# A change to a kernel

A Trainium2 kernel in Tile. Each change is traced through the code before it is run; then its result is given, and at the end why.

## The inputs

From the reference program:

~~~python
kernel_name = 'mk_perceiver_d2_seqx_r4_b8f390'
~~~

The reference program's inputs, by name, type and shape:

~~~text
x: float32 [16, 64, 256]
ctx_1024: float32 [16, 1601, 256]
mask_BxS_ik1: int32 [16, 64]
L0_xattn_Wq: float32 [256, 256]
L0_xattn_bq: float32 [256]
L0_xattn_Wk: float32 [256, 256]
L0_xattn_bk: float32 [256]
L0_xattn_Wv: float32 [256, 256]
L0_xattn_bv: float32 [256]
L0_xattn_Wfc: float32 [256, 256]
L0_xattn_bfc: float32 [256]
L0_attn_W_DQ: float32 [128, 16]
L0_attn_W_UQ: float32 [16, 128]
L0_attn_W_DKV: float32 [256, 16]
L0_attn_W_UKV: float32 [32, 256]
L0_attn_W_QR: float32 [64, 16]
L0_attn_W_KR: float32 [64, 16]
L0_attn_W_O: float32 [16, 16]
L0_attn_q_norm_w: float32 [16]
L0_attn_k_norm_w: float32 [16]
L0_ffn_tile_sigs: float32 [8, 32]
L0_ffn_W: float32 [8, 256, 256]
L0_ffn_b: float32 [8, 256]
L1_xattn_Wq: float32 [256, 256]
L1_xattn_bq: float32 [256]
L1_xattn_Wk: float32 [256, 256]
L1_xattn_bk: float32 [256]
L1_xattn_Wv: float32 [256, 256]
L1_xattn_bv: float32 [256]
L1_attn_W_in: float32 [2056, 256]
L1_attn_conv_w: float32 [512, 1, 4]
L1_attn_conv_b: float32 [512]
L1_attn_A_log: float32 [8, 64]
L1_attn_D: float32 [8]
L1_attn_dt_bias: float32 [8]
L1_attn_W_out: float32 [256, 512]
L1_ffn_gate_w: float32 [64, 256]
L1_ffn_gate_bias: float32 [64]
L1_ffn_We_gate: float32 [64, 256, 128]
L1_ffn_We_up: float32 [64, 256, 128]
L1_ffn_We_down: float32 [64, 128, 256]
L1_ffn_Ws_gate: float32 [256, 128]
L1_ffn_Ws_up: float32 [256, 128]
L1_ffn_Ws_down: float32 [128, 256]
~~~

## The kernel

This version passes the check below. Parts that the changes do not touch are left out, as marked.

~~~python
import math
from contextlib import ExitStack
import numpy as np
import concourse.bass as bass
import concourse.tile as tile
from concourse import mybir
from concourse._compat import with_exitstack
F32 = mybir.dt.float32
I32 = mybir.dt.int32
U32 = mybir.dt.uint32
AF = mybir.ActivationFunctionType
ALU = mybir.AluOpType
AX = mybir.AxisListType
PSUM = bass.MemoryType.PSUM
P = 128
B, S, D = 16, 64, 256
NTOK = B * S
NG = NTOK // P
SK = 1601
KC = 12
KMAIN = KC * P
KREM = SK - KMAIN
H, HD = 16, 16
NT_FFN = 8
# ... lines 25 to 27 left out
E, F, TOPK = 64, 128, 8
# ... lines 29 to 34 left out
_COLS = {}
def _layout(parts):
    at = 0
    for name, width in parts:
        _COLS[name] = (at, width)
        at += width
    return at
NCONST = _layout(
# ... lines 43 to 49 stand in the diff
        ("rev", 8),
        ("pe", 128),
        ("nsel", 2),
        ("kmat", (NL + 1) * 128),
        ("lvl", NL * 64),
        ("before", 128),
        ("ones", 128),
        ("base", 64),
    ]
)
NCONST1 = _COLS["kmat"][0]
def _constants():
    c = np.zeros((P, NCONST), np.float32)
    def put(name, a):
        at, width = _COLS[name]
        c[: a.shape[0], at : at + width] = a.reshape(a.shape[0], width)
# ... lines 66 to 72 stand in the diff
    put("tri", np.broadcast_to((g[None, :] < g[:, None])[None], (P, 8, 8)))
    put("rev", np.broadcast_to((8 - g)[None], (P, 8)))
    pos = np.arange(S, dtype=np.float32)[:, None]
    div = np.exp(np.arange(0, 32, 2, dtype=np.float32) * np.float32(-math.log(10000.0) / 32))
    ang = (pos * div).astype(np.float32)
    pe = np.zeros((S, 32), np.float32)
    pe[:, 0::2] = np.sin(ang)
    pe[:, 1::2] = np.cos(ang)
    put("pe", np.concatenate([pe.T, pe.T], axis=1))
    km = np.zeros((P, NL + 1, P), np.float32)
    lv = np.zeros((P, NL, 64), np.float32)
    for lev in range(NL):
# ... lines 85 to 91 left out
        right = np.array([t for t in range(P) if t % (2 * h) >= h])
        lv[:, lev, :] = (i[:, None] // (2 * h) == right[None, :] // (2 * h)) & (i[:, None] % (2 * h) < h)
    km[:, NL, :] = np.eye(P)
    put("kmat", km)
    put("lvl", lv)
    put("before", (i[:, None] < i[None, :]))
    put("ones", np.ones((P, P)))
    put("base", np.broadcast_to(NOSLOT - CAP * np.arange(E)[None, :], (P, E)))
    put("nsel", (i[:, None] // 64 == np.arange(2)[None, :]))
    return c
def _bc(ap, axis, n):
    v = ap.unsqueeze(axis)
    shape = list(v.shape)
    shape[axis] = n
    return v.to_broadcast(shape)
@with_exitstack
def perceiver_kernel(ctx: ExitStack, tc: tile.TileContext, a: dict, consts: bass.AP, out: bass.AP):
    nc = tc.nc
    V, A, G, T = nc.vector, nc.scalar, nc.gpsimd, nc.tensor
    cst = ctx.enter_context(tc.tile_pool(name="cst", bufs=1))
    small = ctx.enter_context(tc.tile_pool(name="small", bufs=4))
    work = ctx.enter_context(tc.tile_pool(name="work", bufs=2))
    ct = cst.tile([P, NCONST1], F32, name="ct")
    nc.sync.dma_start(out=ct, in_=consts[:, 0:NCONST1])
    def const(name, rows=P):
        at, width = _COLS[name]
        return ct[:rows, at : at + width]
    def const2(name):
        at, width = _COLS[name]
        return ct2[:, at - NCONST1 : at - NCONST1 + width]
    ident = const("ident")
    dram = ctx.enter_context(tc.tile_pool(name="dram", bufs=1, space=bass.MemoryType.DRAM))
    xbuf = dram.tile([NSLOT, D], F32, name="xbuf")
    ybuf = dram.tile([NSLOT, D], F32, name="ybuf")
    x = cst.tile([P, NG, D], F32, name="x")
    nc.scalar.dma_start(out=x, in_=a["x"].rearrange("b s d -> (b s) d").rearrange("(g p) d -> p g d", p=P))
    neghalf = cst.tile([P, 32], F32, name="neghalf")
    G.memset(neghalf, -0.5)
    ones = cst.tile([1, P], F32, name="ones")
    G.memset(ones, 1.0)
    zero = cst.tile([P, P], F32, name="zero")
    G.memset(zero, 0.0)
    xbuf0 = xbuf.rearrange("(p n) (c d) -> p (n c) d", p=P, c=2)
    def clear(lo, hi):
        nc.sync.dma_start(out=xbuf0[:, 2 * lo : 2 * hi, :], in_=_bc(zero, 1, 2 * (hi - lo)))
    flip = [0]
    def evac(dst, src):
        flip[0] ^= 1
        if flip[0]:
            V.tensor_copy(dst, src)
        else:
            A.copy(dst, src)
    def layernorm(src, name, xn=None):
        st = small.tile([P, 6], F32, tag="ln_st", name=f"st_{name}")
        V.bn_stats(st, src)
        mv = small.tile([P, 2], F32, tag="ln_mv", name=f"mv_{name}")
        V.bn_aggr(mv, st)
        ve = small.tile([P, 1], F32, tag="ln_ve", name=f"ve_{name}")
        V.tensor_scalar(ve, mv[:, 1:2], 1e-5, None, ALU.add)
        rs = small.tile([P, 1], F32, tag="ln_rs", name=f"rs_{name}")
        G.tensor_tensor(rs, ve, neghalf[:, 0:1], ALU.pow)
        if xn is None:
            xn = work.tile([P, D], F32, tag="xn", name=f"xn_{name}")
        V.tensor_scalar(xn, src, mv[:, 0:1], rs, ALU.subtract, ALU.mult)
        return xn
    def normed_T(src, name, pool, dst=None):
        xn = layernorm(src, name)
        ps = pool.tile([P, 2, P], F32, tag="t", name=f"psx_{name}")
        for c in range(2):
            T.transpose(ps[:, c, :], xn[:, c * P : (c + 1) * P], ident)
        if dst is None:
# ... lines 163 to 197 stand in the diff
        def add_rows(name, src):
            n = src.shape[0]
            nc.scalar.dma_start(out=rows[at[0] : at[0] + n, :], in_=src)
            where[name] = at[0]
            at[0] += n
        for name in ("L0_xattn_bq", "L0_xattn_bk", "L0_xattn_bv", "L1_xattn_bq", "L1_xattn_bk", "L1_attn_conv_b"):
            add_rows(name, a[name].rearrange("(r p) -> r p", p=P))
        add_rows("L1_attn_A_log", a["L1_attn_A_log"].rearrange("(r n) s -> r (n s)", n=2))
        for name in ("L0_attn_q_norm_w", "L0_attn_k_norm_w"):
            src = a[name]
            nc.scalar.dma_start(
                out=rows[at[0] : at[0] + 1, :].rearrange("r (h d) -> r h d", d=HD),
                in_=_bc(src.unsqueeze(0), 1, 8),
            )
            where[name] = at[0]
            at[0] += 1
        nrow = at[0]
        ps = pst([P, 28], "ps_rows")
        T.transpose(ps[:, 0:nrow], rows[0:nrow, :], ident[0:nrow, 0:nrow])
        cols = cst.tile([P, 28], F32, name="cols")
        V.tensor_copy(cols[:, 0:nrow], ps[:, 0:nrow])
        def col(name, j=0, n=1):
            return cols[:, where[name] + j : where[name] + j + n]
        mi = stg.tile([NG, P], I32, tag="mi", bufs=1, name="mi")
        nc.scalar.dma_start(out=mi, in_=a["mask_BxS_ik1"].rearrange("b s -> (b s)").rearrange("(g p) -> g p", p=P))
        mf = stg.tile([NG, P], F32, tag="mf", bufs=1, name="mf")
        V.tensor_scalar(mf, mi, 0.0, None, ALU.not_equal)
        ps = pst([P, NG], "ps_mask")
        T.transpose(ps, mf, ident[0:NG, 0:NG])
        scl0 = cst.tile([P, NG], F32, name="scl0")
        V.tensor_scalar(scl0, ps, 1.0 / 16.0, None, ALU.mult)
        scl1 = cst.tile([P, NG], F32, name="scl1")
        G.memset(scl1, 1.0 / 16.0)
        def load_w(name, pool=stg, tag="wl"):
            t = pool.tile([P, 2, D], F32, tag=tag, name=f"w_{name}")
# ... lines 233 to 239 stand in the diff
                    T.transpose(pt[:, r, :], w[:, r, c * P : (c + 1) * P], ident)
                evac(o[:, c, :], pt.rearrange("p r k -> p (r k)"))
            return o
        def product(lhs, rhs, name):
            o = w1.tile([P, 2, D], F32, tag=f"pr_{name}", name=f"pr_{name}")
            pm = psm([P, 2, D], f"pspr_{name}")
            for c in range(2):
                for k in range(2):
                    T.matmul(pm[:, c, :], lhsT=lhs[:, k, c * P : (c + 1) * P], rhs=rhs[:, k, :], start=k == 0, stop=k == 1)
            evac(o, pm)
            return o
        def vecs(lhs, rhs_cols, name):
            o = w1.tile([P, 2], F32, tag=f"vc_{name}", name=f"vc_{name}")
            pm = psm([P, 2], f"psvc_{name}")
# ... lines 254 to 257 left out
            return o
        def dot_all(u, v, name):
            o = w1.tile([P, 1], F32, tag=f"dt_{name}", name=f"dt_{name}")
            ub = stg.tile([P, 2, P], F32, tag="ub", bufs=1, name=f"ub_{name}")
            V.tensor_copy(ub, _bc(u, 2, P))
            pm = psm([P, 1], f"psdt_{name}")
            for k in range(2):
# ... lines 265 to 279 stand in the diff
        for k in range(2):
            T.matmul(pm, lhsT=bvb[:, k, :], rhs=wfT[:, k, :], start=k == 0, stop=False)
# ... lines 282 to 374 stand in the diff
            bd = const("bd")
            dq = stg.tile([P, HD], F32, tag="dq", bufs=1, name="dq")
            nc.scalar.dma_start(out=dq, in_=a["L0_attn_W_DQ"])
            uq = stg.tile([HD, P], F32, tag="uq", bufs=1, name="uq")
            nc.scalar.dma_start(out=uq, in_=a["L0_attn_W_UQ"])
            dkv = stg.tile([P, 2, HD], F32, tag="dkv", bufs=1, name="dkv")
            nc.scalar.dma_start(out=dkv, in_=a["L0_attn_W_DKV"].rearrange("(c p) d -> p c d", p=P))
            ukv = stg.tile([2 * HD, 2 * P], F32, tag="ukv", bufs=1, name="ukv")
            nc.scalar.dma_start(out=ukv, in_=a["L0_attn_W_UKV"])
            qr = stg.tile([64, HD], F32, tag="qr", bufs=1, name="qr")
            nc.scalar.dma_start(out=qr, in_=a["L0_attn_W_QR"])
            kr = stg.tile([64, HD], F32, tag="kr", bufs=1, name="kr")
# ... lines 387 to 392 stand in the diff
                T.transpose(pt[:, 16 + 32 * c : 48 + 32 * c], ukv[:, c * P : (c + 1) * P], ident[0:32, 0:32])
            T.transpose(pt[0:HD, 80:96], wo, ident[0:16, 0:16])
            ut = stg.tile([P, 80], F32, tag="ut", bufs=1, name="ut")
            V.tensor_copy(ut, pt[:, 0:80])
# ... lines 397 to 403 stand in the diff
            T.matmul(pm, lhsT=rep(dq, P, HD, "dq"), rhs=rep(ut[:, 0:16], P, HD, "uq"), start=True, stop=True)
            V.tensor_tensor(wqk[:, 0, :], pm, bd, ALU.mult)
            pm = psm([P, P], "ps_bdk")
# ... lines 407 to 522 stand in the diff
            V.scalar_tensor_tensor(sgn, sg, 0.0, pos, ALU.is_lt, ALU.subtract, reverse1=True)
            pt = pst([32, NT_FFN], "ps_sg")
# ... lines 525 to 530 stand in the diff
            V.reduce_max(mx, pm, AX.X)
            key = stg.tile([P, NT_FFN], F32, tag="rkey", bufs=1, name="rkey")
            V.scalar_tensor_tensor(key, pm, mx, const("rev"), ALU.is_ge, ALU.mult)
            km = stg.tile([P, 1], F32, tag="rkm", bufs=1, name="rkm")
# ... lines 535 to 546 stand in the diff
            V.tensor_copy(fb, pm)
            sel = stg.tile([NT_FFN, NT_FFN, P], F32, tag="sel", bufs=1, name="sel")
            V.tensor_copy(sel, _bc(ident[0:NT_FFN, 0:NT_FFN], 2, P))
            ohb = w1.tile([P, NT_FFN, P], F32, name="ohb")
            for half in range(2):
                pm = psm([P, 4, P], f"ps_ohb{half}")
# ... lines 553 to 558 stand in the diff
                nc.sync.dma_start(out=wl, in_=a["L0_ffn_W"][t].rearrange("(c p) d -> p c d", p=P))
                for c in range(2):
                    pt = pst([P, 2, P], f"ps_fw_{t}_{c}")
# ... lines 562 to 578 stand in the diff
                            py,
                            lhsT=xm[:, t, c, :],
                            rhs=fw[:, 2 * h + t, c, :],
# ... lines 582 to 603 stand in the diff
    rt = ctx.enter_context(tc.tile_pool(name="rt", bufs=1))
    rts = ctx.enter_context(tc.tile_pool(name="rts", bufs=2))
    loaded = []
    def load_expert(e):
        wg = ring.tile([P, 2, F], F32, tag="wg", name=f"ewg_{e}")
        wu = ring.tile([P, 2, F], F32, tag="wu", name=f"ewu_{e}")
# ... lines 610 to 614 left out
        loaded.append((e, wg, wu, wd))
    xtok = rt.tile([P, NG, DI], F32, name="xtok")
    xr = xtok[:, :, 0:D]
    xnTm = rt.tile([P, 2, NTOK], F32, name="xnTm")
    wt = rt.tile([P, NG, E], F32, name="wt")
    key = rt.tile([P, NG, E], F32, name="key")
    k8 = rt.tile([P, NG, TOPK], F32, name="k8")
    idx = rt.tile([P, NG, TOPK], I32, name="idx")
    seen = rt.tile([P, E], F32, name="seen")
    most = rt.tile([P, 1], I32, name="most")
# ... lines 625 to 628 left out
    def load_route(psp):
        nc.scalar.dma_start(out=gw, in_=a["L1_ffn_gate_w"])
        nc.scalar.dma_start(out=gb, in_=a["L1_ffn_gate_bias"].partition_broadcast(P))
        pt = psp.tile([P, 2, E], F32, tag="t", name="ps_gw")
        for c in range(2):
            T.transpose(pt[:, c, :], gw[:, c * P : (c + 1) * P], ident[0:E, 0:E])
        V.tensor_copy(gwT, pt)
    def route(g, ps_t, ps_m):
        def tmp(shape, name):
            return rts.tile(shape, F32, tag=name, name=f"{name}_{g}")
        tk = slice(g * P, (g + 1) * P)
        layernorm(x[:, g, :], f"mo{g}", xr[:, g, :])
        pt = ps_t.tile([P, 2, P], F32, tag="t", name=f"psx_mo{g}")
        for c in range(2):
            T.transpose(pt[:, c, :], xr[:, g, c * P : (c + 1) * P], ident)
        evac(xnTm[:, :, tk], pt)
        pl = ps_m.tile([P, E], F32, tag="m", name=f"ps_logit_{g}")
# ... lines 646 to 648 left out
        A.activation(sig, pl, AF.Exp, scale=-1.0)
        V.tensor_scalar(sig, sig, 1.0, None, ALU.add)
        V.reciprocal(sig, sig)
        sc = tmp([P, E], "sc")
        V.tensor_tensor(sc, sig, gb, ALU.add)
        scg = sc.rearrange("p (g k) -> p g k", k=8)
        hi, lo, n = scg, None, 4
        while n:
# ... lines 657 to 659 left out
            if lo is not None:
# ... lines 661 to 665 left out
        more, same = tmp([P, 8, 8], "more"), tmp([P, 8, 8], "same")
# ... lines 667 to 684 left out
        T.matmul(pp, lhsT=const2("before"), rhs=sel, start=True, stop=g == 0)
# ... lines 686 to 721 left out
    with ExitStack() as p2:
        ps_t = p2.enter_context(tc.tile_pool(name="ps_t2", bufs=2, space=PSUM))
        ps_m = p2.enter_context(tc.tile_pool(name="ps_m2", bufs=2, space=PSUM))
        ps_g = p2.enter_context(tc.tile_pool(name="ps_g2", bufs=2, space=PSUM))
        w2 = p2.enter_context(tc.tile_pool(name="w2", bufs=1))
        setup = p2.enter_context(ExitStack())
        wrk = setup.enter_context(tc.tile_pool(name="wrk2", bufs=2))
# ... lines 729 to 756 left out
        xnT = xnTm
# ... lines 758 to 767 left out
        pt = ps_t.tile([P, 2, NH], F32, tag="t", name="ps_wdt")
# ... lines 769 to 790 left out
            xs_ = wrk.tile([P, NTOK], F32, tag="xs", name=f"xs_{j}")
# ... lines 792 to 798 left out
        wrk = p2.enter_context(tc.tile_pool(name="wrk3", bufs=2))
# ... lines 800 to 832 left out
        po = sp("po")
# ... lines 834 to 849 left out
        for g in range(NG):
# ... lines 851 to 875 left out
            cT = wrk.tile([P, 4 * P], F32, tag="cT2", name=f"cT_{g}")
# ... lines 877 to 948 left out
        py = ps_y.tile([P, 2, D], F32, tag="y", name=f"ps_sy_{q}")
# ... lines 950 to 952 left out
    xs = {}
# ... lines 954 to 958 left out
        xs[e] = xg
    xTs, hTs = {}, {}
    def turn(e):
        pt = ps_x.tile([P, 2, CAP], F32, tag="x", name=f"ps_xT_{e}")
        for c in range(2):
            for s in range(NBLK):
                T.transpose(pt[:, c, s * BLK : (s + 1) * BLK], xs[e][:, s, c * P : (c + 1) * P], ident[0:BLK, 0:BLK])
        xT = hid.tile([P, 2, CAP], F32, tag="xT", name=f"xT_{e}")
        V.tensor_copy(xT, pt)
        xTs[e] = xT
    def up(e):
        _, wg, wu, _ = loaded[e + 1]
# ... lines 971 to 981 left out
        py = ps_y.tile([BLK, NBLK, D], F32, tag="y", name=f"ps_ey_{e}")
# ... lines 983 to 1076 left out
~~~

## The check

Each version is built for the chip and then run in the instruction-level simulator with its race detector on. The run must end, and the outputs must be finite and agree with the reference within bounds. A version can fail by a data race, a semaphore race, a deadlock, NaN or inf, wrong values, a read of memory that it has not written, or a refusal by the build. The simulator fills memory that was never written with NaN and refuses most reads of bytes that still belong to an earlier tile. Tile gives a tile its slot at its first write; tiles of one tag take their slots in the order in which the code first writes them, while other ready work may be reordered; a deadlock over slots is found when the kernel is built. The race detector takes semaphore waits and drains, with what follows from them, as order. Queue order serves between TensorE's matmuls and transposes, except in the row-tile case below; on another engine it does not order a compute instruction's write after an earlier compute instruction's read, whatever the distance. It also counts as data races, when nothing orders them, two engines on one PSUM bank and 32-partition quadrant, reads included; two matmuls from different row tiles of one tiling mode into one bank and quadrant; and two Pool instructions in which different Q7 cores both read or both write the same 16 partitions, the cores being counted from each operand's start partition. A wait on an engine's compute instruction covers its earlier compute instructions. Most reads of SBUF or PSUM bytes last written under another tensor's name are refused, padding included.

## Change 1, to the kernel above

~~~diff
--- before.py
+++ after.py
@@ -43,7 +43,7 @@
     [
         ("ident", 128),
         ("bd", 128),
-        ("hmask", 8),
+        ("hmask", 2),
         ("vmask", 128),
         ("causal", 64),
         ("tri", 64),
@@ -66,7 +66,7 @@
     i = np.arange(P)
     put("ident", np.eye(P))
     put("bd", (i[:, None] // HD == i[None, :] // HD))
-    put("hmask", (i[:, None] // HD == np.arange(8)[None, :]))
+    put("hmask", (i[:, None] // HD % 2 == np.arange(2)[None, :]))
     put("vmask", (i[:, None] // 64 == (i[None, :] // HD) % 2))
     put("causal", np.where(np.arange(64)[None, :] <= i[:, None] % 64, 0.0, -1.0e30))
     g = np.arange(8)
@@ -163,35 +163,69 @@
             dst = work.tile([P, 2, P], F32, tag="xnT", name=f"xnT_{name}")
         evac(dst, ps)
         return dst
+    def drive(makers):
+        todo, active, holder, now = list(makers), [], None, 0.0
+        while todo or active:
+            while todo and len(active) < 2:
+                active.append({"gen": todo.pop(0)(), "at": now, "want": False})
+            free = [c for c in active if not c["want"] or holder in (None, id(c))]
+            c = next((c for c in free if c["at"] <= now), None) or min(free, key=lambda c: c["at"])
+            now = max(now, c["at"])
+            if c["want"]:
+                holder, c["want"] = id(c), False
+            got = next(c["gen"], None)
+            if got is None:
+                active.remove(c)
+                continue
+            cost, gap, sign = (*got, "")[0:3]
+            now += cost
+            c["at"] = now + gap
+            if sign == "want":
+                c["want"] = True
+            if sign == "free":
+                holder = None
     with ExitStack() as p1:
-        ps_s = p1.enter_context(tc.tile_pool(name="ps_s", bufs=1, space=PSUM))
-        ps_t = p1.enter_context(tc.tile_pool(name="ps_t", bufs=2, space=PSUM))
-        ps_m = p1.enter_context(tc.tile_pool(name="ps_m", bufs=2, space=PSUM))
+        ps_b = p1.enter_context(tc.tile_pool(name="ps_b", bufs=8, space=PSUM))
         w1 = p1.enter_context(tc.tile_pool(name="w1", bufs=1))
         wrk = p1.enter_context(tc.tile_pool(name="wk", bufs=2))
+        cxa = p1.enter_context(tc.tile_pool(name="cxa", bufs=2))
         setup = p1.enter_context(ExitStack())
         stg = setup.enter_context(tc.tile_pool(name="stg", bufs=4))
-        def psm(shape, name):
-            return ps_m.tile(shape, F32, tag="m", name=name)
-        def pst(shape, name):
-            return ps_t.tile(shape, F32, tag="t", name=name)
-        ctxs = {}
+        cxb = []
+        def psb(shape, name):
+            return ps_b.tile(shape, F32, tag="b", name=name)
+        pst = psm = psb
+        def tile1(shape, name):
+            return wrk.tile(shape, F32, tag="k", bufs=14, name=name)
+        def tile2(shape, name):
+            return wrk.tile(shape, F32, tag="d", bufs=9, name=name)
+        cns, cTs = {}, {}
         def load_ctx(b):
-            cn = cx.tile([P, KC + 1, D], F32, tag="cn", name=f"cn_{b}")
+            if b >= B:
+                return
+            if b % 5 < 2:
+                cn = cxa.tile([P, KC + 1, D], F32, tag="cn", name=f"cn_{b}")
+            else:
+                cn = cxb[0].tile([P, KC + 1, D], F32, tag="cn", bufs=3, name=f"cn_{b}")
             nc.sync.dma_start(out=cn[:, 0:KC, :], in_=a["ctx_1024"][b, 0:KMAIN, :].rearrange("(p c) d -> p c d", c=KC))
             nc.sync.dma_start(out=cn[0:KREM, KC, :], in_=a["ctx_1024"][b, KMAIN:SK, :])
-            cT = cx.tile([P, 2, SK], F32, tag="cT", name=f"cT_{b}")
-            for c in range(2):
-                for q in range(KC // 4):
+            cns[b] = cn
+        def turn_ctx(b):
+            cn = cns[b]
+            cT = (cxb[0] if b // 2 % 2 else cxa).tile([P, 2, SK], F32, tag="cT", bufs=2, name=f"cT_{b}")
+            cTs[b] = cT
+            for q in range(KC // 4):
+                for c in range(2):
                     ps = pst([P, 4, P], f"psc_{b}_{c}_{q}")
                     for j in range(4):
                         T.transpose(ps[:, j, :], cn[:, 4 * q + j, c * P : (c + 1) * P], ident)
                     evac(cT[:, c, q * 512 : (q + 1) * 512], ps.rearrange("p j k -> p (j k)"))
+                    yield 0.55, 0
             ps = pst([P, 2, KREM], f"psr_{b}")
             for c in range(2):
                 T.transpose(ps[:, c, :], cn[0:KREM, KC, c * P : (c + 1) * P], ident[0:KREM, 0:KREM])
             evac(cT[:, :, KMAIN:SK], ps)
-            ctxs[b] = (cn, cT)
+            yield 0.2, 0
         rows = stg.tile([28, P], F32, tag="rows", bufs=1, name="rows")
         at = [0]
         where = {}
@@ -233,7 +267,7 @@
             nc.sync.dma_start(out=t, in_=a[name].rearrange("(c p) d -> p c d", p=P))
             return t
         def transposed(w, name):
-            o = stg.tile([P, 2, D], F32, tag="wT", name=f"wT_{name}")
+            o = stg.tile([P, 2, D], F32, tag="wT", bufs=2, name=f"wT_{name}")
             for c in range(2):
                 pt = pst([P, 2, P], f"pswT_{name}_{c}")
                 for r in range(2):
@@ -265,15 +299,18 @@
                 T.matmul(pm, lhsT=ub[:, k, :], rhs=v[:, k : k + 1], start=k == 0, stop=k == 1)
             V.tensor_copy(o, pm)
             return o
-        wq, wk, wv, wf = (load_w(f"L0_xattn_{n}") for n in ("Wq", "Wk", "Wv", "Wfc"))
+        wq, wk = (load_w(f"L0_xattn_{n}") for n in ("Wq", "Wk"))
+        load_ctx(0)
+        wv, wf = (load_w(f"L0_xattn_{n}") for n in ("Wv", "Wfc"))
+        load_ctx(1)
+        bfc = stg.tile([1, D], F32, tag="brow", bufs=1, name="bfc")
+        nc.scalar.dma_start(out=bfc, in_=a["L0_xattn_bfc"].unsqueeze(0))
         A0 = product(wq, wk, "A0")
         bA0 = vecs(wk, col("L0_xattn_bq", 0, 2), "bA0")
         u0 = vecs(wq, col("L0_xattn_bk", 0, 2), "u0")
         s0 = dot_all(col("L0_xattn_bq", 0, 2), col("L0_xattn_bk", 0, 2), "s0")
         wfT = transposed(wf, "Wfc")
         M0 = product(wv, wfT, "M0")
-        bfc = stg.tile([1, D], F32, tag="brow", bufs=1, name="bfc")
-        nc.scalar.dma_start(out=bfc, in_=a["L0_xattn_bfc"].unsqueeze(0))
         bvb = stg.tile([P, 2, P], F32, tag="ub", bufs=1, name="bvb")
         V.tensor_copy(bvb, _bc(col("L0_xattn_bv", 0, 2), 2, P))
         pm = psm([P, D], "ps_m0")
@@ -282,93 +319,141 @@
         T.matmul(pm, lhsT=ones, rhs=bfc, start=False, stop=True)
         m0 = w1.tile([P, D], F32, name="m0")
         V.tensor_copy(m0, pm)
+        wts = {"a": (A0, bA0, u0, s0, M0, m0)}
         def load_L1():
             wq, wk = (load_w(f"L1_xattn_{n}") for n in ("Wq", "Wk"))
-            wqT, wkT = transposed(wq, "L1q"), transposed(wk, "L1k")
+            M1 = load_w("L1_xattn_Wv", w1, "L1v")
+            m1 = w1.tile([P, D], F32, name="m1")
+            nc.scalar.dma_start(out=m1, in_=a["L1_xattn_bv"].partition_broadcast(P))
+            yield 0, 0
+            wqT = transposed(wq, "L1q")
+            yield 0.6, 0
+            wkT = transposed(wk, "L1k")
+            yield 0.6, 0.5
             A1 = product(wqT, wkT, "A1")
+            yield 0.9, 0
             bA1 = vecs(wkT, col("L1_xattn_bq", 0, 2), "bA1")
             u1 = vecs(wqT, col("L1_xattn_bk", 0, 2), "u1")
             s1 = dot_all(col("L1_xattn_bq", 0, 2), col("L1_xattn_bk", 0, 2), "s1")
-            M1 = load_w("L1_xattn_Wv", w1, "L1v")
-            m1 = w1.tile([P, D], F32, name="m1")
-            nc.scalar.dma_start(out=m1, in_=a["L1_xattn_bv"].partition_broadcast(P))
-            return A1, bA1, u1, s1, M1, m1
-        def cross(g, wts, scl, lay):
-            Aw, bA, u, s, M, m = wts
+            yield 2.0, 0
+            wts["b"] = (A1, bA1, u1, s1, M1, m1)
+        def cross(g, lay):
+            Aw, bA, u, s, M, m = wts[lay]
+            scl = (scl0 if lay == "a" else scl1)[:, g : g + 1]
             nm = f"{lay}_{g}"
             xs = x[:, g, :]
-            xnT = normed_T(xs, f"xa{nm}", ps_t)
-            xb = wrk.tile([P, D], F32, tag="xb", name=f"xb_{nm}")
+            xn = layernorm(xs, f"xa{nm}", tile1([P, D], f"xn_{nm}"))
+            yield 0, 2.7
+            xnT = turned(xn, f"xa{nm}")
+            yield 0.3, 0.5
+            xb = tile1([P, D], f"xb_{nm}")
             G.tensor_tensor(xb, xs, m, ALU.add)
             pq = psm([P, 2, P], f"pq_{nm}")
             for c in range(2):
                 for k in range(2):
                     T.matmul(pq[:, c, :], lhsT=Aw[:, k, c * P : (c + 1) * P], rhs=xnT[:, k, :], start=k == 0, stop=k == 1)
-            qT = wrk.tile([P, 2, P], F32, tag="qT", name=f"qT_{nm}")
-            for c in range(2):
-                V.tensor_scalar(qT[:, c, :], pq[:, c, :], bA[:, c : c + 1], None, ALU.add)
+            qT = tile1([P, 2, P], f"qT_{nm}")
+            V.tensor_scalar(qT[:, 0, :], pq[:, 0, :], bA[:, 0:1], None, ALU.add)
+            A.activation(qT[:, 1, :], pq[:, 1, :], AF.Identity, bias=bA[:, 1:2])
             pc = psm([P, 1], f"pc_{nm}")
             for k in range(2):
                 T.matmul(pc, lhsT=xnT[:, k, :], rhs=u[:, k : k + 1], start=k == 0, stop=k == 1)
             cc = small.tile([P, 1], F32, tag="cc", name=f"cc_{nm}")
             V.tensor_tensor(cc, pc, s, ALU.add)
-            sc = ps_s.tile([P, 4, 512], F32, tag="s", name=f"sc_{nm}")
+            yield 1.3, 0.2, "want"
+            mx4 = small.tile([P, 4], F32, tag="mx4", name=f"mx4_{nm}")
+            scs, pas = [], []
             for j in range(4):
                 n = min(512, SK - 512 * j)
+                sc = psb([P, n], f"sc_{nm}_{j}")
                 for c in range(2):
                     for b in range(2):
                         T.matmul(
-                            sc[b * 64 : (b + 1) * 64, j, 0:n],
+                            sc[b * 64 : (b + 1) * 64, :],
                             lhsT=qT[:, c, b * 64 : (b + 1) * 64],
-                            rhs=ctxs[2 * g + b][1][:, c, 512 * j : 512 * j + n],
+                            rhs=cTs[2 * g + b][:, c, 512 * j : 512 * j + n],
                             start=c == 0,
                             stop=c == 1,
                         )
-            scf = sc.rearrange("p j k -> p (j k)")[:, 0:SK]
+                V.reduce_max(mx4[:, j : j + 1], sc, AX.X)
+                scs.append(sc)
+                if j < 3:
+                    yield 1.75, 0
             mx = small.tile([P, 1], F32, tag="mx", name=f"mx_{nm}")
-            V.reduce_max(mx, scf, AX.X)
+            V.reduce_max(mx, mx4, AX.X)
             tot = small.tile([P, 1], F32, tag="tot", name=f"tot_{nm}")
             V.tensor_tensor(tot, mx, cc, ALU.add)
             off = small.tile([P, 1], F32, tag="off", name=f"off_{nm}")
-            V.tensor_scalar(off, cc, tot, scl[:, g : g + 1], ALU.subtract, ALU.mult)
-            pa = at_p.tile([P, SK], F32, tag="pa", name=f"pa_{nm}")
+            V.tensor_scalar(off, cc, tot, scl, ALU.subtract, ALU.mult)
+            sm4 = small.tile([P, 4], F32, tag="sm4", name=f"sm4_{nm}")
+            for j in range(4):
+                n = min(512, SK - 512 * j)
+                pa = tile2([P, n], f"pa_{nm}_{j}")
+                A.activation(pa, scs[j], AF.Exp, bias=off, scale=scl, accum_out=sm4[:, j : j + 1])
+                pas.append(pa)
+            yield 0.3, 2.0, "free"
             sm = small.tile([P, 1], F32, tag="sm", name=f"sm_{nm}")
-            A.activation(pa, scf, AF.Exp, bias=off, scale=scl[:, g : g + 1], accum_out=sm)
+            V.reduce_sum(sm, sm4, AX.X)
             ri = small.tile([P, 1], F32, tag="ri", name=f"ri_{nm}")
             V.reciprocal(ri, sm)
-            paT = at_p.tile([P, KC + 1, P], F32, tag="paT", bufs=1, name=f"paT_{nm}")
-            for q in range(KC // 4):
-                pt = pst([P, 4, P], f"pspa_{nm}_{q}")
-                for j in range(4):
-                    T.transpose(pt[:, j, :], pa[:, (4 * q + j) * P : (4 * q + j + 1) * P], ident)
-                evac(paT[:, 4 * q : 4 * q + 4, :], pt)
-            pt = pst([KREM, P], f"pspr_{nm}")
-            T.transpose(pt, pa[:, KMAIN:SK], ident)
-            evac(paT[0:KREM, KC, :], pt)
             po = psm([P, D], f"po_{nm}")
-            for k in range(KC + 1):
-                r = P if k < KC else KREM
+            paTs = {}
+            def turn(j):
+                n = min(512, SK - 512 * j)
+                k = (n + P - 1) // P
+                pt = pst([min(n, P), k, P], f"pspa_{nm}_{j}")
+                for i in range(k):
+                    T.transpose(pt[:, i, :], pas[j][:, i * P : min(n, (i + 1) * P)], ident)
+                paT = tile2([min(n, P), k, P], f"paT_{nm}_{j}")
+                evac(paT, pt)
+                paTs[j] = paT
+            def weigh(j, i):
+                k, r = 4 * j + i, P if j < 3 else KREM
                 for b in range(2):
                     T.matmul(
                         po[b * 64 : (b + 1) * 64, :],
-                        lhsT=paT[0:r, k, b * 64 : (b + 1) * 64],
-                        rhs=ctxs[2 * g + b][0][0:r, k, :],
+                        lhsT=paTs[j][:, i, b * 64 : (b + 1) * 64],
+                        rhs=cns[2 * g + b][0:r, k, :],
                         start=k == 0,
                         stop=k == KC,
                     )
-            o = wrk.tile([P, D], F32, tag="ks", bufs=1, name=f"o_{nm}")
+            turn(0)
+            yield 0.55, 0.1
+            turn(1)
+            yield 0.55, 0.1
+            for j in range(3):
+                for i in range(4):
+                    weigh(j, i)
+                    if i == 1:
+                        yield 1.05, 0
+                yield 1.05, 0
+                if j < 2:
+                    turn(j + 2)
+                    yield 0.5, 0
+            weigh(3, 0)
+            yield 0.5, 0.6
+            o = tile1([P, D], f"o_{nm}")
             A.activation(o, po, AF.Copy, scale=ri)
             pt = pst([P, 2, P], f"poT_{nm}")
             for c in range(2):
                 T.transpose(pt[:, c, :], o[:, c * P : (c + 1) * P], ident)
-            oT = wrk.tile([P, 2, P], F32, tag="oT", name=f"oT_{nm}")
+            oT = tile1([P, 2, P], f"oT_{nm}")
             V.tensor_copy(oT, pt)
+            yield 0.3, 0.5
             py = psm([P, D], f"py_{nm}")
             for c in range(2):
                 T.matmul(py, lhsT=oT[:, c, :], rhs=M[:, c, :], start=c == 0, stop=c == 1)
             V.tensor_tensor(xs, py, xb, ALU.add)
+            yield 0.45, 0
+        def turned(xn, name):
+            ps = psb([P, 2, P], f"psx_{name}")
+            for c in range(2):
+                T.transpose(ps[:, c, :], xn[:, c * P : (c + 1) * P], ident)
+            dst = tile1([P, 2, P], f"xnT_{name}")
+            evac(dst, ps)
+            return dst
         def rep(src, k, n, name):
-            o = stg.tile([k, 8, n], F32, tag="rep", bufs=6, name=f"rep_{name}")
+            o = stg.tile([k, 8, n], F32, tag="rep", bufs=4, name=f"rep_{name}")
             V.tensor_copy(o, _bc(src, 1, 8))
             return o.rearrange("k h n -> k (h n)")
         def load_mla():
@@ -387,6 +472,11 @@
             nc.scalar.dma_start(out=kr, in_=a["L0_attn_W_KR"])
             wo = stg.tile([HD, HD], F32, tag="wo", bufs=1, name="wo")
             nc.scalar.dma_start(out=wo, in_=a["L0_attn_W_O"])
+            nw = stg.tile([P, 2, 8, HD], F32, tag="nw", bufs=1, name="nw")
+            for i, n in enumerate("qk"):
+                nc.scalar.dma_start(out=nw[:, i, :, :], in_=_bc(a[f"L0_attn_{n}_norm_w"].partition_broadcast(P), 1, 8))
+            nwf = nw.rearrange("p i h d -> p i (h d)")
+            yield 0, 0
             pt = pst([P, 128], "ps_mla")
             T.transpose(pt[:, 0:16], uq, ident[0:16, 0:16])
             for c in range(2):
@@ -397,7 +487,8 @@
             woT = stg.tile([HD, HD], F32, tag="woT", bufs=1, name="woT")
             V.tensor_copy(woT, pt[0:HD, 80:96])
             ukT = ut[:, 16:80].rearrange("p (c j) -> p c j", c=2)
-            wqk = w1.tile([P, 2, P], F32, name="wqk")
+            yield 0.6, 0.4
+            wqk = w1.tile([P, 3, P], F32, name="wqk")
             wvo = w1.tile([P, P], F32, name="wvo")
             wkr = w1.tile([P, P], F32, name="wkr")
             pm = psm([P, P], "ps_bdq")
@@ -407,116 +498,161 @@
             for c in range(2):
                 T.matmul(pm, lhsT=rep(dkv[:, c, :], P, HD, f"dk{c}"), rhs=rep(ukT[:, c, 0:HD], P, HD, f"uk{c}"), start=c == 0, stop=c == 1)
             V.tensor_tensor(wqk[:, 1, :], pm, bd, ALU.mult)
+            V.tensor_tensor(wqk[:, 2, :], wqk[:, 1, :], nwf[:, 0, :], ALU.mult)
+            V.tensor_tensor(wqk[:, 2, :], wqk[:, 2, :], nwf[:, 1, :], ALU.mult)
+            yield 0.8, 0
             pm = psm([P, P], "ps_bdr")
             T.matmul(pm, lhsT=rep(kr, 64, HD, "kr"), rhs=rep(qr, 64, HD, "qr"), start=True, stop=True)
             V.tensor_tensor(wkr, pm, bd, ALU.mult)
+            V.tensor_tensor(wkr, wkr, nwf[:, 0, :], ALU.mult)
             pm = psm([HD, HD], "ps_avT")
             for c in range(2):
                 T.matmul(pm, lhsT=ukT[:, c, HD : 2 * HD], rhs=dkv[:, c, :], start=c == 0, stop=c == 1)
             avT = stg.tile([HD, HD], F32, tag="avT", bufs=1, name="avT")
             V.tensor_copy(avT, pm)
+            yield 0.5, 0.4
             pm = psm([P, P], "ps_bdv")
             T.matmul(pm, lhsT=rep(avT, HD, HD, "av"), rhs=rep(woT, HD, HD, "wo"), start=True, stop=True)
             V.tensor_tensor(wvo, pm, bd, ALU.mult)
-            wn = w1.tile([P, 1], F32, name="wn")
-            V.tensor_tensor(wn, col("L0_attn_q_norm_w"), col("L0_attn_k_norm_w"), ALU.mult)
-            return wqk, wvo, wkr, wn
-        def mla(g, wts):
-            wqk, wvo, wkr, wn = wts
+            vbs = [w1.tile([P, 2, 4, 34], F32, name=f"vb{i}") for i in range(4)]
+            for vb in vbs:
+                V.tensor_copy(vb[:, :, :, 32:34], _bc(_bc(const("nsel"), 1, 4), 1, 2))
+            wts["m"] = (wqk, wvo, wkr, vbs)
+            yield 0.3, 0
+        def mla(g):
+            wqk, wvo, wkr, vbs = wts["m"]
             xs = x[:, g, :]
-            xnT = normed_T(xs, f"ml{g}", ps_t)
-            pq = psm([P, 2, 2 * P], f"mq_{g}")
-            for c in range(2):
-                T.matmul(pq[:, c, :], lhsT=xnT[:, c, :], rhs=wqk.rearrange("p j k -> p (j k)"), start=True, stop=True)
-            pqf = pq.rearrange("p c k -> p (c k)")
-            sq = wrk.tile([P, 512], F32, tag="s1", name=f"msq_{g}")
-            A.activation(sq, pqf, AF.Square)
+            xn = layernorm(xs, f"ml{g}", tile1([P, D], f"xn_ml{g}"))
+            yield 0, 2.7
+            xnT = turned(xn, f"ml{g}")
+            yield 0.3, 0.5
+            pqs = []
+            sq = tile2([P, 2, 2 * P], f"msq_{g}")
+            for c in range(2):
+                pq = psm([P, 3 * P], f"mq_{g}_{c}")
+                T.matmul(pq, lhsT=xnT[:, c, :], rhs=wqk.rearrange("p j k -> p (j k)"), start=True, stop=True)
+                A.activation(sq[:, c, :], pq[:, 0 : 2 * P], AF.Square)
+                pqs.append(pq)
             ms = small.tile([P, 32], F32, tag="mms", name=f"mms_{g}")
-            V.reduce_sum(ms, sq.rearrange("p (n d) -> p n d", d=HD), AX.X)
+            V.reduce_sum(ms, sq.rearrange("p c (n d) -> p (c n) d", d=HD), AX.X)
             me = small.tile([P, 32], F32, tag="mme", name=f"mme_{g}")
             V.tensor_scalar(me, ms, 1.0 / HD, EPS_RMS, ALU.mult, ALU.add)
             rr = small.tile([P, 32], F32, tag="mrr", name=f"mrr_{g}")
-            G.tensor_tensor(rr, me, neghalf, ALU.pow)
-            qk = wrk.tile([P, 512], F32, tag="qk", bufs=1, name=f"mqk_{g}")
-            V.tensor_tensor(
-                qk.rearrange("p (n d) -> p n d", d=HD),
-                pqf.rearrange("p (n d) -> p n d", d=HD),
-                _bc(rr, 2, HD),
-                ALU.mult,
-            )
-            pt = pst([P, 4, P], f"mt_{g}")
-            for j in range(4):
-                T.transpose(pt[:, j, :], qk[:, j * P : (j + 1) * P], ident)
-            ptv = pt.rearrange("p (c j) k -> p c j k", c=2)
-            qT = wrk.tile([P, 2, P], F32, tag="qT", name=f"mqT_{g}")
-            V.tensor_copy(qT, ptv[:, :, 0, :])
-            ks = wrk.tile([P, 2, P], F32, tag="ks", bufs=1, name=f"mks_{g}")
-            V.tensor_scalar(ks, ptv[:, :, 1, :], wn, None, ALU.mult)
-            pk = psm([P, 2, P], f"mk_{g}")
-            for c in range(2):
-                T.matmul(pk[:, c, :], lhsT=wkr, rhs=xnT[:, c, :], start=True, stop=True)
-            kT = wrk.tile([P, 2, P], F32, tag="kT", name=f"mkT_{g}")
-            V.scalar_tensor_tensor(kT, pk, col("L0_attn_q_norm_w"), ks, ALU.mult, ALU.add)
-            sm = small.tile([P, H], F32, tag="msm", name=f"msm_{g}")
-            po = ps_t.tile([P, D], F32, tag="t", name=f"mo_{g}")
-            eTs, vbs = [], []
-            for c in range(2):
-                kb = wrk.tile([P, 2, 8, 64], F32, tag="kb", bufs=1, name=f"mkb_{g}_{c}")
-                G.tensor_tensor(
+            V.tensor_scalar(rr.bitcast(I32), me.bitcast(I32), -0.5, 1597463007.0, ALU.mult, ALU.add)
+            for i in range(4):
+                t = small.tile([P, 32], F32, tag="mt", name=f"mt_{g}_{i}")
+                V.tensor_tensor(t, rr, rr, ALU.mult)
+                V.scalar_tensor_tensor(t, t, -0.5, me, ALU.mult, ALU.mult)
+                V.scalar_tensor_tensor(rr, t, 1.5, rr, ALU.add, ALU.mult)
+            qk = tile2([P, 2, 2, P], f"mqk_{g}")
+            for c in range(2):
+                pv = pqs[c].rearrange("p (j n d) -> p j n d", j=3, d=HD)
+                rv = rr.rearrange("p (c j n) -> p c j n", c=2, j=2)
+                for j in range(2):
+                    V.tensor_tensor(
+                        qk[:, c, j, :].rearrange("p (n d) -> p n d", d=HD), pv[:, 2 * j, :, :], _bc(rv[:, c, j, :], 2, HD), ALU.mult
+                    )
+            yield 0.7, 0.1
+            vs = []
+            for c in range(2):
+                xd = tile1([P, 2, 2, 64], f"mxd_{g}_{c}")
+                G.tensor_copy(xd, _bc(xnT[:, c, :].rearrange("p (b k) -> p b k", b=2), 2, 2))
+                pv = psm([P, 2, P], f"mv_{g}_{c}")
+                for b in range(2):
+                    T.matmul(pv[:, b, :], lhsT=xd[:, b, :, :].rearrange("p j k -> p (j k)"), rhs=wvo, start=True, stop=True)
+                vb = vbs[2 * (g % 2) + c]
+                V.tensor_tensor(
+                    vb[:, :, :, 0:32],
+                    pv.rearrange("p b (j k) -> p b j k", k=32),
+                    _bc(const("vmask").rearrange("p (j k) -> p j k", k=32), 1, 2),
+                    ALU.mult,
+                )
+                vs.append(vb)
+            yield 0.9, 3.5
+            ptq = pst([P, 2, P], f"mtq_{g}")
+            ptk = pst([P, 2, P], f"mtk_{g}")
+            for c in range(2):
+                T.transpose(ptq[:, c, :], qk[:, c, 0, :], ident)
+            qT = tile1([P, 2, P], f"mqT_{g}")
+            A.copy(qT, ptq)
+            for c in range(2):
+                T.matmul(ptk[:, c, :], lhsT=wkr, rhs=xnT[:, c, :], start=True, stop=False)
+                T.matmul(ptk[:, c, :], lhsT=qk[:, c, 1, :], rhs=ident, start=False, stop=True)
+            kbs = []
+            for c in range(2):
+                kb = tile1([P, 2, 2, 64], f"mkb_{g}_{c}")
+                V.tensor_tensor(
                     kb,
-                    _bc(kT[:, c, :].rearrange("p (b k) -> p b k", b=2), 2, 8),
+                    _bc(ptk[:, c, :].rearrange("p (b k) -> p b k", b=2), 2, 2),
                     _bc(_bc(const("hmask"), 1, 2), 3, 64),
                     ALU.mult,
                 )
-                pss = psm([P, 512], f"ms_{g}_{c}")
-                for b in range(2):
-                    T.matmul(
-                        pss[b * 64 : (b + 1) * 64, :],
-                        lhsT=qT[:, c, b * 64 : (b + 1) * 64],
-                        rhs=kb[:, b, :, :].rearrange("p h k -> p (h k)"),
-                        start=True,
-                        stop=True,
-                    )
-                s1 = wrk.tile([P, 8, 64], F32, tag="s1", name=f"ms1_{g}_{c}")
-                V.tensor_tensor(s1, pss.rearrange("p (h k) -> p h k", h=8), _bc(const("causal"), 1, 8), ALU.add)
-                mx = small.tile([P, 8], F32, tag="mmx", name=f"mmx_{g}_{c}")
-                V.reduce_max(mx, s1, AX.X)
-                V.tensor_tensor(s1, s1, _bc(mx, 2, 64), ALU.subtract)
-                ee = wrk.tile([P, 8, 64], F32, tag="ee", name=f"mee_{g}_{c}")
-                A.activation(ee, s1, AF.Exp, scale=1.0 / math.sqrt(HD))
-                V.reduce_sum(sm[:, c * 8 : (c + 1) * 8], ee, AX.X)
-                pe = pst([P, 4, P], f"mpe_{g}_{c}")
-                for j in range(4):
-                    T.transpose(pe[:, j, :], ee[:, 2 * j : 2 * j + 2, :].rearrange("p h k -> p (h k)"), ident)
-                eT = wrk.tile([P, 4, P], F32, tag="eT", name=f"meT_{g}_{c}")
-                evac(eT, pe)
-                xd = wrk.tile([P, 2, 2, 64], F32, tag="xd", bufs=1, name=f"mxd_{g}_{c}")
-                V.tensor_copy(xd, _bc(xnT[:, c, :].rearrange("p (b k) -> p b k", b=2), 2, 2))
-                pv = psm([P, 2, P], f"mv_{g}_{c}")
-                for b in range(2):
-                    T.matmul(pv[:, b, :], lhsT=xd[:, b, :, :].rearrange("p j k -> p (j k)"), rhs=wvo, start=True, stop=True)
-                vb = wrk.tile([P, 2, P], F32, tag="vb", name=f"mvb_{g}_{c}")
-                V.tensor_tensor(vb, pv, _bc(const("vmask"), 1, 2), ALU.mult)
-                eTs.append(eT)
-                vbs.append(vb)
-            for c in range(2):
-                for j in range(4):
+                kbs.append(kb)
+            yield 1.2, 1.0, "want"
+            pss = [psm([P, 2, P], f"ms_{g}_{r}") for r in range(4)]
+            for c in range(2):
+                for r in range(4):
                     for b in range(2):
                         T.matmul(
-                            po[b * 64 : (b + 1) * 64, c * P + j * 32 : c * P + (j + 1) * 32],
-                            lhsT=eTs[c][:, j, b * 64 : (b + 1) * 64],
-                            rhs=vbs[c][:, b, j * 32 : (j + 1) * 32],
+                            pss[r][b * 64 : (b + 1) * 64, c, :],
+                            lhsT=qT[r * 32 : (r + 1) * 32, c, b * 64 : (b + 1) * 64],
+                            rhs=kbs[c][r * 32 : (r + 1) * 32, b, :, :].rearrange("p h k -> p (h k)"),
                             start=True,
                             stop=True,
                         )
-            ri = small.tile([P, H], F32, tag="mri", name=f"mri_{g}")
-            V.reciprocal(ri, sm)
-            y = wrk.tile([P, D], F32, tag="xb", name=f"my_{g}")
-            V.tensor_tensor(y.rearrange("p (h d) -> p h d", d=HD), po.rearrange("p (h d) -> p h d", d=HD), _bc(ri, 2, HD), ALU.mult)
+            ees, eTs = [], []
+            for i in range(2):
+                s1 = tile2([P, 8, 64], f"ms1_{g}_{i}")
+                for r in range(2):
+                    V.tensor_tensor(
+                        s1[:, 4 * r : 4 * r + 4, :],
+                        pss[2 * i + r].rearrange("p c (h k) -> p (c h) k", h=2),
+                        _bc(const("causal"), 1, 4),
+                        ALU.add,
+                    )
+                mx = small.tile([P, 8], F32, tag="mmx", name=f"mmx_{g}_{i}")
+                V.reduce_max(mx, s1, AX.X)
+                V.tensor_tensor(s1, s1, _bc(mx, 2, 64), ALU.subtract)
+                ee = tile2([P, 8, 64], f"mee_{g}_{i}")
+                A.activation(ee, s1, AF.Exp, scale=1.0 / math.sqrt(HD))
+                ees.append(ee)
+            yield 1.2, 2.8, "free"
+            for i in range(2):
+                pe = pst([P, 4, P], f"mpe_{g}_{i}")
+                for j in range(4):
+                    T.transpose(pe[:, j, :], ees[i][:, 2 * j : 2 * j + 2, :].rearrange("p h k -> p (h k)"), ident)
+                eT = tile2([P, 4, P], f"meT_{g}_{i}")
+                A.copy(eT, pe)
+                eTs.append(eT)
+                yield 0.55, (1.3, 0.7)[i]
+            po = psm([P, 8, 34], f"mo_{g}")
+            for i in range(2):
+                for r in range(2):
+                    for c in range(2):
+                        for b in range(2):
+                            T.matmul(
+                                po[b * 64 : (b + 1) * 64, 4 * c + 2 * i + r, :],
+                                lhsT=eTs[i][:, 2 * r + c, b * 64 : (b + 1) * 64],
+                                rhs=vs[c][:, b, 2 * i + r, :],
+                                start=True,
+                                stop=True,
+                            )
+            ri = small.tile([P, 8, 2], F32, tag="mri", name=f"mri_{g}")
+            V.reciprocal(ri, po[:, :, 32:34])
+            y = tile1([P, D], f"my_{g}")
+            V.tensor_tensor(
+                y.rearrange("p (j h d) -> p j h d", h=2, d=HD),
+                po[:, :, 0:32].rearrange("p j (h d) -> p j h d", d=HD),
+                _bc(ri, 3, HD),
+                ALU.mult,
+            )
             V.tensor_tensor(xs, xs, y, ALU.add)
+            yield 2.0, 0.8
         def load_ffn():
             sg = stg.tile([NT_FFN, 32], F32, tag="sg", bufs=1, name="sg")
             nc.scalar.dma_start(out=sg, in_=a["L0_ffn_tile_sigs"])
+            bs = stg.tile([NT_FFN, D], F32, tag="bs", bufs=1, name="bs")
+            nc.scalar.dma_start(out=bs, in_=a["L0_ffn_b"])
             pos = stg.tile([NT_FFN, 32], F32, tag="sgp", bufs=1, name="sgp")
             V.tensor_scalar(pos, sg, 0.0, None, ALU.is_gt)
             sgn = stg.tile([NT_FFN, 32], F32, tag="sgn", bufs=1, name="sgn")
@@ -525,6 +661,7 @@
             T.transpose(pt, sgn, ident[0:NT_FFN, 0:NT_FFN])
             sgT = stg.tile([32, NT_FFN], F32, tag="sgT", bufs=1, name="sgT")
             V.tensor_copy(sgT, pt)
+            yield 0.1, 0.5
             pm = psm([P, NT_FFN], "ps_route")
             T.matmul(pm, lhsT=const("pe", 32), rhs=sgT, start=True, stop=True)
             mx = stg.tile([P, 1], F32, tag="rmx", bufs=1, name="rmx")
@@ -535,12 +672,12 @@
             V.reduce_max(km, key, AX.X)
             oh = stg.tile([P, NT_FFN], F32, tag="roh", bufs=1, name="roh")
             V.tensor_scalar(oh, key, km, None, ALU.is_equal)
+            yield 0.2, 1.2
             pt = pst([NT_FFN, P], "ps_oh")
             T.transpose(pt, oh, ident)
             ohT = stg.tile([NT_FFN, P], F32, tag="ohT", bufs=1, name="ohT")
             V.tensor_copy(ohT, pt)
-            bs = stg.tile([NT_FFN, D], F32, tag="bs", bufs=1, name="bs")
-            nc.scalar.dma_start(out=bs, in_=a["L0_ffn_b"])
+            yield 0.2, 0.5
             pm = psm([P, D], "ps_fb")
             T.matmul(pm, lhsT=ohT, rhs=bs, start=True, stop=True)
             fb = w1.tile([P, D], F32, name="fb")
@@ -553,6 +690,7 @@
                 for j in range(4):
                     T.matmul(pm[:, j, :], lhsT=sel[:, half * 4 + j, :], rhs=ohT, start=True, stop=True)
                 evac(ohb[:, half * 4 : half * 4 + 4, :], pm)
+            yield 1.5, 0
             fw = w1.tile([P, NT_FFN, 2, D], F32, name="fw")
             for t in range(NT_FFN):
                 wl = stg.tile([P, 2, D], F32, tag="wl", name=f"fwl_{t}")
@@ -562,17 +700,21 @@
                     for r in range(2):
                         T.transpose(pt[:, r, :], wl[:, r, c * P : (c + 1) * P], ident)
                     evac(fw[:, t, c, :], pt.rearrange("p r k -> p (r k)"))
-            return fw, ohb, fb
-        def ffn(g, wts):
-            fw, ohb, fb = wts
+                yield 0.6, 0.3
+            wts["f"] = (fw, ohb, fb)
+        def ffn(g):
+            fw, ohb, fb = wts["f"]
             xs = x[:, g, :]
-            xnT = normed_T(xs, f"ff{g}", ps_t)
-            xb = wrk.tile([P, D], F32, tag="xb", name=f"fxb_{g}")
+            xn = layernorm(xs, f"ff{g}", tile1([P, D], f"xn_ff{g}"))
+            yield 0, 2.7
+            xnT = turned(xn, f"ff{g}")
+            xb = tile1([P, D], f"fxb_{g}")
             G.tensor_tensor(xb, xs, fb, ALU.add)
+            yield 0.3, 1.2
             py = psm([P, D], f"fpy_{g}")
             for h in range(4):
-                xm = wrk.tile([P, 2, 2, P], F32, tag="xm", name=f"fxm_{g}_{h}")
-                (V, G)[h % 2].tensor_tensor(xm, _bc(xnT, 1, 2), _bc(ohb[:, 2 * h : 2 * h + 2, :], 2, 2), ALU.mult)
+                xm = tile2([P, 2, 2, P], f"fxm_{g}_{h}")
+                V.tensor_tensor(xm, _bc(xnT, 1, 2), _bc(ohb[:, 2 * h : 2 * h + 2, :], 2, 2), ALU.mult)
                 for t in range(2):
                     for c in range(2):
                         T.matmul(
@@ -582,22 +724,35 @@
                             start=h + t + c == 0,
                             stop=h == 3 and t == 1 and c == 1,
                         )
+                yield 1.0 if h else 1.0, 0
             V.tensor_tensor(xs, py, xb, ALU.add)
-        wts0 = (A0, bA0, u0, s0, M0, m0)
-        wts_mla, wts_ffn, wts1 = load_mla(), load_ffn(), load_L1()
-        setup.close()
-        cx = p1.enter_context(tc.tile_pool(name="cx", bufs=4))
-        at_p = p1.enter_context(tc.tile_pool(name="at_p", bufs=2))
-        for g in range(NG + 1):
-            if g < NG:
-                load_ctx(2 * g)
-                load_ctx(2 * g + 1)
+            yield 0, 0.4
+        def chain(g):
+            yield from turn_ctx(2 * g)
+            yield from turn_ctx(2 * g + 1)
+            if g:
+                load_ctx(2 * g + 2)
+                load_ctx(2 * g + 3)
                 clear(12 * g, 12 * g + 12)
-                cross(g, wts0, scl0, "a")
-            if g > 0:
-                mla(g - 1, wts_mla)
-                ffn(g - 1, wts_ffn)
-                cross(g - 1, wts1, scl1, "b")
+            yield from cross(g, "a")
+            while "ready" not in wts:
+                yield 0, 0.5
+            yield from mla(g)
+            yield from ffn(g)
+            yield from cross(g, "b")
+        def prepare():
+            yield from load_L1()
+            yield from load_mla()
+            yield from load_ffn()
+            setup.close()
+            cxb.append(p1.enter_context(tc.tile_pool(name="cxb", bufs=2)))
+            load_ctx(2)
+            load_ctx(3)
+            clear(0, 12)
+            wts["ready"] = True
+        def maker(g):
+            return lambda: chain(g)
+        drive([maker(0), prepare] + [maker(g) for g in range(1, NG)])
     cst2 = ctx.enter_context(tc.tile_pool(name="cst2", bufs=1))
     ct2 = cst2.tile([P, NCONST - NCONST1], F32, name="ct2")
     ring = ctx.enter_context(tc.tile_pool(name="ring", bufs=4))
~~~

### Trace

1. Hunks in order.
- `hmask` goes from 8 to 2 columns, now head parity `i // HD % 2`.
- `drive` interleaves two generators at trace time, with a "want"/"free" lock.
- PSUM pools `ps_s`, `ps_t`, `ps_m` merge into `ps_b`, tag "b", 8 slots. New tags "k" (14 slots), "d" (9 slots), pool `cxa`, later `cxb`.
- `load_ctx` picks a `cn` pool by `b % 5`. `turn_ctx` picks a `cT` pool by `b // 2 % 2`.
- `wT` bufs 2. `load_ctx(0)`, `load_ctx(1)` and `bfc` move earlier.
- `load_L1` becomes a generator.
- `cross`: four one-bank `sc` tiles, `mx4`, `sm4`, `pa`/`paT` per chunk, `qT` half on ScalarE.
- `turned` is new. `rep` bufs 4.
- `load_mla`: `nw`, `wqk` with 3 blocks, scaled `wkr`, four persistent `vbs`.
- `mla`: Newton rsqrt, `ptk` accumulation, row-tiled score matmuls into `pss[r]`, sums through `nsel` columns.
- `load_ffn`, `ffn`: yields and tags. `chain`, `prepare`, the `drive` call.

2. SBUF per partition.
- `cn` is 13·256·4 = 13312 B and `cT` is 2·1601·4 = 12808 B. `cxa` = 2·13312 + 2·12808 = 52240. `cxb` = 3·13312 + 2·12808 = 65552.
- `wk`: 14·1024 + 9·2048 = 32768.
- `w1`: `fw` 16384, `ohb` 4096, A0/M0/A1/M1 8192, m0/m1/fb 3072, `wqk` 1536, `wvo`/`wkr` 1024, `vbs` 4·1088: about 38.7 KB.
- `cst`: `x` 8192, `ct` about 2.4 KB, the rest about 1.3 KB. `small` is a few KB.
- With `work`'s 2048 B the total is near 207,700 B against about 208 KiB. `xbuf` and some tiles are in omitted lines. `stg` is closed before `cxb` opens. It fits on the printed lines with roughly 5 KB to spare.

3. PSUM operand sizes. `mq` is 384 fp32, `po` in `mla` 8·34 = 272, `sc` at most 512. Each fits one bank.

4. `cn` slots. cxa (2 slots) takes b = 0, 1, 5, 6, 10, 11, 15. cxb (3 slots) takes 2, 3, 4, 7, 8, 9, 12, 13, 14.
- Chain 1 begins only when `prepare` ends, so `cxb[0]` exists. It loads 4 (third cxb slot) and 5 (needs cn_0, freed by chain 0's `cross(0,"b")`).
- Chain 0 may still be running then. Its remaining work needs no sync DMA and none of cn_5, so only a stall results. First-write order binds within a tag.
- Chain 2 starts after chain 0 or 1 ends. If chain 0 ended, 6 takes cn_1's slot and 7 needs cn_2 from chain 1, which needs nothing of chain 2.
- Chain 6 loads 14 and 15. Chain 7 returns on `b >= B`.
- Chain g reads `cns[2g]`, loaded by chain g−1 after about 7 µs of its model time. Each chain g above 1 starts after an entire chain ends, so the key likely exists.

5. `cT` slots. Even g use cxa, odd g use cxb. Chain g+2 starts once chain g has ended in trace order, provided chains finish in order; the staggered starts and equal costs give that. Two slots per tag suffice.

6. `wl` tag, 4 slots. wq, wk, wv, wf fill it. Their readers precede `load_L1`. Chain 0's `cross(0,"b")` needs `wts["b"]`, guarded by `"ready"`. `wT`: wfT is released after `ps_m0`, then wqT and wkT are live together: 2. `rep`: two per matmul, four inside the `ps_bdk` group. Closed.

7. Can 8 banks deadlock? Holdings across yields:
- `cross` under the lock holds up to 4 `sc`; all are read by the Exp before "free". Afterwards it holds `po` plus one transient `pt`.
- `mla` holds `pqs` only within one segment, since `qk` is formed before the yield. `ptq`/`ptk` are read before "want". The four `pss` are written and read in one segment.
- `ffn` holds `py`.
- Worst case: 4 `sc` from one chain, and in the other `po`+`pt` (2), `pqs` (2), `ptq`+`ptk` (2). `mla`'s 4 `pss` need the lock. Peak is 6 of 8.

8. Tag "d", 9 slots. `cross` holds 4 `pa`, then paT_0 replaces pa_0: at most 5. `mla` holds `qk` (with `sq` 2), then s1+ee: 3, then ee, ee, eT: 3. Two `cross` chains: A after "free" holds 4, momentarily 5. B creates its 4 `pa` only after its own four score segments (over 5 µs), by which A has run turn(0), turn(1). A at 4 with B at 4 is 8; a turn makes 9 and frees one at once, as transposes free `pa` before `paT` is needed. It stays within 9.

9. Tag "k", 14 slots. `mla` peak: xnT, qT, two kb, transient xd: about 5. `cross` uses xn, xnT, xb, qT, o, oT. Under 14. `small` tags, 4 slots: at most two live per tag; `mt` tiles are consumed in sequence.

10. Two engines on one bank: VectorE and ScalarE both read `pq`, `sc` and `pqs`. These are tile accesses, ordered per bank within a tensor by Tile's tracker.

11. Row tiles. `pss[r]` gets only `qT[r*32:(r+1)*32]` with `kbs[c][r*32:...]`, one row tile per bank. Both operands start at the same partition, 0/32/64/96, and the output at 0 or 64, as the Trainium skill page "TensorE: Matmul & The Clock Gate" requires. When a slot passes from `pss[r]` to another tile, a VectorE read lies between, so waits order it. In `ptk`, c = 0's group ends before c = 1's `start=True`; only bits are cleared, per the Trainium skill page "PSUM — Partial Sum Buffer". `sc` and `po` groups for b = 0, 1 use different quadrants.

12. Values in `mla`.
- `rr` index `(c j n)` matches `sq[:, c, (j n d)]`. q uses block 0; k uses block 2 (weights scaled by both norm vectors on output columns) with the norm from block 1. This equals the old `ks`.
- `xnT.T @ wkr` old form was `wkr.T @ xnT` scaled per partition by q_norm; partitions are `wkr` columns, now prescaled. `qk.T @ ident` is the transpose. Equal.
- Strip r holds heads 2r, 2r+1; `hmask` parity separates them. `ees[i]` index is (r, c, h), so transpose j = 2r + c, matching `eTs[i][:, 2*r + c]`. Output slot 4c + 2i + r covers columns c·128 + 32(2i+r).
- `nsel` column h sums partitions 64h..64h+63: the denominators. `vbs[2*(g%2)+c]` columns 32:34 are written in `load_mla` first.

13. Newton seed. `me.bitcast(I32)` converts to fp32, 1597463007 − bits/2 is about 1e9, error about 64 units, irrelevant for a seed. Four iterations from 3.5 % reach fp32 accuracy. Int32 in and out of `tensor_scalar` in SBUF is an aligned 4-byte operand.

14. Unwritten reads. `cn[0:KREM, KC]` is read with r = 65 only; paT_3 is [65, 1, 128], fully written. k = 12 carries `stop`. `mx4`, `sm4` are fully written before reduction. `clear` covers the same ranges 0..96.

15. No certain fault appears. The riskiest places are slot deadlock under the scheduler's reordering (counts in steps 7 and 8 close it), the SBUF margin, and the row-tiled matmul at partition 96, whose race is closed by `pss = [psm(...) for r in range(4)]`. The forecast is a pass.

Verdict before the run: it passes the check (chance of passing: 62 in 100).

### Result

The version passed the check. It also gave the right result on a Trainium2 chip.

## Why change 1 passed

A near version failed with a data race:

~~~text
PsumBankConflict: PSUM bank conflict (core 0): PE WRITE(ms_0_0_852) and the earlier PE WRITE(ms_0_0_852) both use PSUM bank 6, partitions 0-31, and nothing orders them: the earlier instruction is PE instruction #292 and engine PE is only synchronized with PE instructions through #289. PSUM collision: two Tensor Engine matmuls from different row tiles (stationary operands at SBUF partitions 0 and 32, tiling mode 32x64) write the same PSUM bank quadrant (partitions 0-63 and 0-63) without ordering. The PE array runs different row tiles of one tiling mode concurrently; on trn2 this is NRT error 1004 (PSUM_COLLISION) at 4 or more fp32 columns per matmul and silently wrong sums at 1-2 columns.
[cut]
~~~

From that version to this one:

~~~diff
--- before.py
+++ after.py
@@ -589,12 +589,11 @@
                 )
                 kbs.append(kb)
-            yield 1.2, 1.0
-            ees, eTs = [], []
-            for c in range(2):
-                pss = psm([P, 512], f"ms_{g}_{c}")
+            yield 1.2, 1.0, "want"
+            pss = [psm([P, 2, P], f"ms_{g}_{r}") for r in range(4)]
+            for c in range(2):
                 for r in range(4):
                     for b in range(2):
                         T.matmul(
-                            pss[b * 64 : (b + 1) * 64, r * P : (r + 1) * P],
+                            pss[r][b * 64 : (b + 1) * 64, c, :],
                             lhsT=qT[r * 32 : (r + 1) * 32, c, b * 64 : (b + 1) * 64],
                             rhs=kbs[c][r * 32 : (r + 1) * 32, b, :, :].rearrange("p h k -> p (h k)"),
@@ -602,32 +601,41 @@
                             stop=True,
                         )
-                s1 = tile2([P, 8, 64], f"ms1_{g}_{c}")
-                V.tensor_tensor(s1, pss.rearrange("p (h k) -> p h k", h=8), _bc(const("causal"), 1, 8), ALU.add)
-                mx = small.tile([P, 8], F32, tag="mmx", name=f"mmx_{g}_{c}")
+            ees, eTs = [], []
+            for i in range(2):
+                s1 = tile2([P, 8, 64], f"ms1_{g}_{i}")
+                for r in range(2):
+                    V.tensor_tensor(
+                        s1[:, 4 * r : 4 * r + 4, :],
+                        pss[2 * i + r].rearrange("p c (h k) -> p (c h) k", h=2),
+                        _bc(const("causal"), 1, 4),
+                        ALU.add,
+                    )
+                mx = small.tile([P, 8], F32, tag="mmx", name=f"mmx_{g}_{i}")
                 V.reduce_max(mx, s1, AX.X)
                 V.tensor_tensor(s1, s1, _bc(mx, 2, 64), ALU.subtract)
-                ee = tile2([P, 8, 64], f"mee_{g}_{c}")
+                ee = tile2([P, 8, 64], f"mee_{g}_{i}")
                 A.activation(ee, s1, AF.Exp, scale=1.0 / math.sqrt(HD))
                 ees.append(ee)
-                yield 1.0, 2.0 * c
-            for c in range(2):
-                pe = pst([P, 4, P], f"mpe_{g}_{c}")
+            yield 1.2, 2.8, "free"
+            for i in range(2):
+                pe = pst([P, 4, P], f"mpe_{g}_{i}")
                 for j in range(4):
-                    T.transpose(pe[:, j, :], ees[c][:, 2 * j : 2 * j + 2, :].rearrange("p h k -> p (h k)"), ident)
-                eT = tile2([P, 4, P], f"meT_{g}_{c}")
+                    T.transpose(pe[:, j, :], ees[i][:, 2 * j : 2 * j + 2, :].rearrange("p h k -> p (h k)"), ident)
+                eT = tile2([P, 4, P], f"meT_{g}_{i}")
                 A.copy(eT, pe)
                 eTs.append(eT)
-                yield 0.55, 1.0
+                yield 0.55, (1.3, 0.7)[i]
             po = psm([P, 8, 34], f"mo_{g}")
-            for c in range(2):
-                for j in range(4):
-                    for b in range(2):
-                        T.matmul(
-                            po[b * 64 : (b + 1) * 64, 4 * c + j, :],
-                            lhsT=eTs[c][:, j, b * 64 : (b + 1) * 64],
-                            rhs=vs[c][:, b, j, :],
-                            start=True,
-                            stop=True,
-                        )
+            for i in range(2):
+                for r in range(2):
+                    for c in range(2):
+                        for b in range(2):
+                            T.matmul(
+                                po[b * 64 : (b + 1) * 64, 4 * c + 2 * i + r, :],
+                                lhsT=eTs[i][:, 2 * r + c, b * 64 : (b + 1) * 64],
+                                rhs=vs[c][:, b, 2 * i + r, :],
+                                start=True,
+                                stop=True,
+                            )
             ri = small.tile([P, 8, 2], F32, tag="mri", name=f"mri_{g}")
             V.reciprocal(ri, po[:, :, 32:34])
~~~

The weakest place was the new score matmul in `mla`. Each `lhsT=qT[r * 32 : (r + 1) * 32, ...]` starts at SBUF partition 0, 32, 64 or 96, so the four values of `r` are four row tiles. Queue order on TensorE does not order different row tiles of one tiling mode that write one bank and quadrant. The Trainium skill page "PSUM — Partial Sum Buffer" states that two such writes into one bank and quadrant collide, and the message agrees.

The line that keeps it right is `pss = [psm([P, 2, P], f"ms_{g}_{r}") for r in range(4)]`. Each row tile writes its own tile, and the four live tiles sit in four banks. Inside `pss[r]`, all four matmuls share one row tile, so queue order suffices.

The near version had `pss = psm([P, 512], f"ms_{g}_{c}")` with outputs at columns `r * P : (r + 1) * P`. All four row tiles wrote one bank. The message names `ms_0_0_852`, bank 6, stationary operands at partitions 0 and 32, outputs on partitions 0-63: that is `r = 0` against `r = 1`, both `b = 0`, for `g = 0`, `c = 0`. Disjoint columns did not separate them. The earlier passing kernel also wrote one `pss` bank, but its `qT[:, c, ...]` spanned all 128 partitions, a single row tile.

The trace in hindsight. Step 11 decided it: one row tile per `pss[r]` bank. Three steps hold false statements. Step 2: `ct` is 652 columns, 2608 B, not "about 2.4 KB"; `xbuf` "in omitted lines" is wrong, it is printed and lies in DRAM. Step 4: "loaded by chain g−1" is false for g = 1, because chain 0 loads nothing and `prepare` calls `load_ctx(2)` and `load_ctx(3)`. Step 12: no `xnT.T @ wkr` is formed; old and new both use `lhsT=wkr, rhs=xnT[:, c, :]`, and only the place of the q_norm scale moved, so the equality still holds. Step 5 assumed that chains finish in order, and step 8 that A's first two turns come before B's `pa` tiles. The pass settles SBUF fit and slot deadlock.

To carry over. When a change slices a matmul's operands into 32-partition strips, check that each strip's output goes to its own PSUM tile; different columns of one bank do not keep row tiles apart.
